# A change to a kernel

A Trainium2 kernel in raw Bass. Each change is traced through the code before it is run; then its result is given, and at the end why.

## The inputs

From the reference program:

~~~python
kernel_name = 'mk_xattn_ffn_d1_seqx_r8_4c5127'
~~~

The reference program's inputs, by name, type and shape:

~~~text
x: float32 [32, 64, 256]
ctx_2048: float32 [32, 64, 256]
L0_xattn_ln_w: float32 [256]
L0_xattn_ln_b: float32 [256]
L0_xattn_wq: float32 [2048, 256]
L0_xattn_wq_scale: float32 []
L0_xattn_q_in_scale: float32 [256]
L0_xattn_wqx: float32 [2048, 256]
L0_xattn_wqx_scale: float32 []
L0_xattn_qx_in_scale: float32 [256]
L0_xattn_wk: float32 [1024, 256]
L0_xattn_wk_scale: float32 []
L0_xattn_k_in_scale: float32 [256]
L0_xattn_wv: float32 [1024, 256]
L0_xattn_wv_scale: float32 []
L0_xattn_v_in_scale: float32 [256]
L0_xattn_w_kv_x: float32 [2048, 256]
L0_xattn_qln_w: float32 [128]
L0_xattn_qln_b: float32 [128]
L0_xattn_kln_w: float32 [128]
L0_xattn_kln_b: float32 [128]
L0_xattn_qxln_w: float32 [128]
L0_xattn_qxln_b: float32 [128]
L0_xattn_kxln_w: float32 [128]
L0_xattn_kxln_b: float32 [128]
L0_xattn_wproj: float32 [256, 4096]
L0_xattn_proj_w_scale: float32 []
L0_xattn_proj_in_scale: float32 []
L0_xattn_proj_smooth: float32 [4096]
L0_ffn_router_w: float32 [256, 8]
L0_ffn_w1: float32 [8, 256, 1024]
L0_ffn_w2: float32 [8, 512, 256]
L0_ffn_w_gate: float32 [256, 1024]
L0_ffn_w_up: float32 [256, 1024]
L0_ffn_w_down: float32 [1024, 256]
~~~

## The kernel

This version passes the check below. Parts that the changes do not touch are left out, as marked.

~~~python
from contextlib import ExitStack
import concourse.bass as bass
from concourse import mybir
F32 = mybir.dt.float32
F16 = mybir.dt.float16
BF16 = mybir.dt.bfloat16
U16 = mybir.dt.uint16
U32 = mybir.dt.uint32
I32 = mybir.dt.int32
ALU = mybir.AluOpType
ACT = mybir.ActivationFunctionType
AX = mybir.AxisListType
RADD = bass.bass_isa.ReduceOp.add
RMAX = bass.bass_isa.ReduceOp.max
P = 128
B, S, H = 32, 64, 256
T = B * S
NT = T // P
KT = H // P
D = 128
NH, G = 16, 8
HPG = NH // G
BANK = 512
HC = BANK // D
NK, NQ, NV = G // HC, NH // HC, G // HC
NN = 3
GU = 4
NG = 2 * (NK + NQ + NV)
KP = 2 * NH
EPS = 1e-5
SCALE = float(D) ** -0.5
# ... lines 32 to 56 left out
def build(nc, x, ctxT, cols, w_all, wprojT,
# ... lines 58 to 60 left out
    with ExitStack() as top:
        def sb(name, shape, dt, stack=top, side=None):
            return stack.enter_context(nc.sbuf_tensor(name, shape, dt, side=side))
        def bank(name, stack=top):
            return stack.enter_context(nc.psum_tensor(name, [P, BANK], F32))
        def sem(name):
            return top.enter_context(nc.semaphore(name))
# ... lines 68 to 91 left out
        dense = top.enter_context(ExitStack())
        xhl = sb("xhl", [P, 2, KT, T], F16, dense, "right")
        xh, xl = xhl[:, 0, :, :], xhl[:, 1, :, :]
        attn = top.enter_context(ExitStack())
# ... lines 96 to 99 left out
        w_hi[0], w_lo[0] = (sb(n, [P, KT, KB * BANK], F16, attn, "right") for n in ("w_hi0", "w_lo0"))
        ctxh = sb("ctxh", [P, NT, KT, P], F16, attn, "right")
        ctxl = sb("ctxl", [P, NT, KT, P], F16, attn, "right")
        w_hi[1], w_lo[1] = (sb(n, [P, KT, KB * BANK], F16, attn, "right") for n in ("w_hi1", "w_lo1"))
# ... lines 104 to 106 left out
        rsm = sb("rsm", [P, KP], F32, attn)
        cout = sb("cout", [P, 1], F32, attn)
        names = ("share_set aT_done aTh_done aTl_done wst_in1 wst_in0 cscaled w16_in0 "
# ... lines 110 to 113 left out
                 "ptev_done pt_done cev_done pv_done catq_done x1_done po_done ssq_done sq_done exp_done rs_done "
# ... lines 115 to 122 left out
        def after(eng, name, count):
            if not (isinstance(count, int) and count <= 0):
                eng.wait_ge(s[name], count)
        def flat(ap):
            return ap.rearrange("p a b -> p (a b)")
        def row(ap, i):
            return flat(ap[:, bass.ds(i, 1), :])
        banks = top.enter_context(ExitStack())
        with ExitStack() as ph:
            cmat = sb("cmat", [P, P], F32, ph)
            xr = sb("xr", [P, 2 * H], F16, ph)
            cmat16 = sb("cmat16", [P, P], F16, ph)
            n2 = sb("n2", [P, H], F32, ph)
            lnT = sb("lnT", [P, KT, P], F32, ph)
            y16 = sb("y16", [P, 2, KT, P], BF16, ph)
            mv = sb("mv", [P, NT, 2], F32, ph)
            st1 = sb("st1", [P, 4, 6], F32, ph)
            var12 = sb("var12", [P, NT], F32, ph)
            rstd12 = sb("rstd12", [P, NT], F32, ph)
            inssq = sb("inssq", [P, 4, KT], F32, ph)
            ssum = sb("ssum", [P, 4], F32, ph)
            half4, shift4, root4, spow, sinv = (sb(n, [P, 4], F32, ph) for n in ("half4", "shift4", "root4", "spow", "sinv"))
            snorm = sb("snorm", [P, 4, KT], F32, ph)
            rin = sb("rin", [P, 4, KT], F32, ph)
            rinr = sb("rinr", [P, 4, KT], F32, ph)
            unit1 = sb("unit1", [P, 5], F32, ph)
            rsmr = sb("rsmr", [P, KP], F32, ph)
            cout1 = sb("cout1", [P, 1], F32, ph)
            wscale = sb("wscale", [P, KT, NG], F32, ph)
            sqsum = sb("sqsum", [P, 9], F32, ph)
            rwsq = sb("rwsq", [P, KT * E], F32, ph)
            csum = sb("csum", [P, 3], F32, ph)
# ... lines 155 to 161 stand in the diff
            root = sb("root", [P, 2, NN, HC], F32, ph)
            rstd = sb("rstd", [P, 2, NN, HC], F32, ph)
            nrm = sb("nrm", [P, NN, BANK], F32, ph)
            kT = sb("kT", [P, 2, GU, P], F32, ph)
            qT = sb("qT", [P, 2, GU * 2, HPG * S], F32, ph)
            v = sb("v", [P, 4, GU, D], F32, ph)
            prob = sb("prob", [P, 2, GU * 2, S], F32, ph)
            mx = sb("mx", [P, 2, GU * 2], F32, ph)
            sm = sb("sm", [P, 2, GU * 2], F32, ph)
            rc = sb("rc", [P, 2, GU * 2], F32, ph)
            probT = sb("probT", [P, 2, GU, P], F32, ph)
            cat16 = sb("cat16", [P, GU * HPG, P], BF16, ph)
            catq = sb("catq", [P, 2, GU * HPG, P], F16, ph)
            b_pj = [bank(f"b_pj{n}", banks) for n in range(2)]
# ... lines 176 to 182 stand in the diff
            def rows16(ap):
                return ap.rearrange("p (h i) -> p h i", i=H)
            def ring(t):
                return t % RING
            w16 = [rows16(catq[:, n, :, :].rearrange("p a b -> p (a b)")) for n in range(2)]
            w16 += [rows16(flat(cat16[:, :, :]).bitcast(F16)), rows16(nst[:, 0:HC * H // 2].bitcast(F16))]
            w32 = [rows16(xhl[:, n // 2, n % 2, :].bitcast(F32)) for n in range(4)]
            v16 = [rows16(p[:, n, :, :].rearrange("p a b -> p (a b)").bitcast(F16))
                   for p in (prob, probT) for n in range(2)]
            cstage = wproj[:, :, :].rearrange("p a b -> p (a b)").bitcast(F32)
            CTX = ((0, 1), (1, 4), (4, 8), (8, 12), (12, NT))
            def ctx_part(ap, n):
                a, b = CTX[n]
                return ap[:, a:b, :, :].rearrange("p t k c -> p (t k c)")
            def ctx_source(n):
                a, b = CTX[n]
                return cstage[:, a * KT * P:b * KT * P]
            b_w = (b_o[0], b_o[1], b_acc)
            b_sum = b_pt
            ORDER = ((0, 1, 2, 3),) * 4
            PARTS = (JK, JQ, JV, JQX)
            PAIR = ((0, 0), (0, 1), (1, 0), (1, 1), (0, 2), (0, 3), (1, 2), (1, 3))
            SLOTS = PAIR + tuple((t, r) for t in range(2, NT) for r in range(4))
            UNITS = tuple((g, n) for g in (0, 1) for n in range(8)) \
                + tuple((g, n) for group in ((2, 3, 4, 5), (0, 1, 6, 7)) for g in (2, 3) for n in group)
            PREP = 7
            ROWS = -5
            SHARED_SLOT = 57
            def group_of(g, m):
                return 8 * (g // 2) + ((g % 2) if m == 0 else 6 + g % 2 if m == 3 else 1 + 2 * (g % 2) + m)
            def is_wide(g, m):
# ... lines 214 to 227 left out
            def wide(ap, n):
                return ap.unsqueeze(2).to_broadcast([P, ap.shape[1], n])
# ... lines 230 to 273 left out
            def pe_project(c):
                def step(pe, N):
# ... lines 276 to 278 left out
                    if c != 1:
                        after(pe, "sq_done", NN * N + max(c - 1, 0))
                    o = b_pj[c % 2][:, :]
                    at = (u, 2 + 2 * u, 3 + 2 * u, 6 + u)[c] * BANK
# ... lines 283 to 295 left out
                    for k in range(KT):
                        for n_, (a, w) in enumerate(terms):
                            x = xq_all[:, ring(i), k, a, :] if isinstance(a, int) else a[:, bass.ds(i, 1), k, :].rearrange("p a t -> p (a t)")
                            last = pe.matmul(o, x, w[kind][:, k, at:at + BANK],
# ... lines 300 to 302 left out
            def pe_transpose(c):
                def step(pe, N):
                    m = NN * N + c
                    pe.wait_ge(s["norm_done"], m + 1)
                    after(pe, "tev_done", m)
                    for hd in range(HC):
                        if c == 0:
                            o = b_tr[:, hd * P:(hd + 1) * P]
                        else:
                            o = b_tr[:, :].rearrange("p (g b h s) -> p g b h s", b=2, h=HPG,
                                                     s=S)[:, hd // HPG, :, hd % HPG, :]
# ... lines 314 to 316 left out
            def pe_scores(pe, N):
                r = SLOTS[N][1]
                pe.wait_ge(s["tev_done"], NN * N + NN)
                after(pe, "sub_done", N)
                for g in range(GU):
                    for b in range(2):
                        for h in range(HPG):
                            rows = slice(h * S, (h + 1) * S)
                            last = pe.matmul(b_sc[rows, (g * 2 + b) * S:(g * 2 + b + 1) * S], qT[:, r % 2, g * 2 + b, rows],
                                             kT[:, r % 2, g, b * S:(b + 1) * S], start=True, stop=True)
# ... lines 327 to 344 left out
            def pe_values(pe, N):
# ... lines 346 to 348 left out
                after(pe, "cev_done", N)
                for g in range(GU):
                    for b in range(2):
                        last = pe.matmul(b_o[b][:, g * P:(g + 1) * P], v[b * S:(b + 1) * S, N % 4, g, :],
                                         probT[b * S:(b + 1) * S, r % 2, g, :], start=True, stop=True)
# ... lines 354 to 361 left out
                    for k in range(KT):
                        last = pe.transpose(b_t[:, a, k, :], xr[:, a * H + k * P:a * H + (k + 1) * P], ident16[:, :])
                last.then_inc(s["t3_done"], 1)
            def pe_route(pe, t):
                pe.wait_ge(s["xh_done"], t + 1)
                if isinstance(t, int) and t >= NT - 2:
                    pe.wait_ge(s["wsc_step"], 6)
                o = flat(b_lg[:, bass.ds(t, 1), :])
                for k in range(KT):
                    pe.matmul(o, xh[:, k, bass.ts(t, P)], rw16[:, k, :], start=(k == 0), stop=False)
                for k in range(KT):
                    last = pe.matmul(o[:, 0:E], xl[:, k, bass.ts(t, P)], rw16[:, k, 0:E], start=False, stop=(k == KT - 1))
                last.then_inc(s["router_done"], 1)
            def out_sum(t):
                return b_acc[:, H:2 * H] if t == 1 else b_acc[:, 0:H]
            def pe_out(pe, N):
                i, r = SLOTS[N]
                pe.wait_ge(s["catq_done"], N + 1)
                if N == 6:
                    pe.wait_ge(s["x1_done"], 1)
                if r == 0 and i >= 2:
                    pe.wait_ge(s["x1_done"], i)
                    for t in {2: (), 3: (0, 1)}.get(i, (i - 2,)):
                        pe_route(pe, t)
                if i == 0:
                    pe.wait_ge(s[f"wproj_in{r}"], 16)
                n = GU * HPG
                for hd in range(n):
                    last = pe.matmul(out_sum(i), catq[:, r % 2, hd, :], wproj[:, r * n + hd, :],
                                     start=(r == 0 and hd == 0 and i != 1), stop=(r == 3 and hd == n - 1),
                                     skip_group_check=(i < 2))
                last.then_inc(s["po_done"], 1)
# ... lines 394 to 403 stand in the diff
                    r = SLOTS[N][1]
                    act.wait_ge(s["proj_done"], 4 * N + c + 1)
                    bk = b_pj[c % 2][:, :]
                    if c < NN:
                        after(act, "norm_done", NN * N + c - 2 * NN + 1)
                        act.activation(raw[:, r % 2, c, :], bk, ACT.Copy).then_inc(s["raw_done"], 1)
                    else:
                        after(act, "pv_done", N - 3)
                        dst = flat(v[:, N % 4, :, :])
                        j = JV if r < 2 else 4
                        act.activation(dst, bk, ACT.Copy, scale=unit[:, j:j + 1]).then_inc(s["raw_done"], 1)
                return step
            def act_tev(c):
                def step(act, N):
                    r = SLOTS[N][1]
                    kind = r // 2
                    act.wait_ge(s["t_done"], NN * N + c + 1)
                    if c == 0:
                        after(act, "sc_done", N - 1)
                    dst = kT[:, r % 2, :, :] if c == 0 else qT[:, r % 2, (c - 1) * 4:c * 4, :]
                    at = C_HLN + 2 * ((HLN_K if c == 0 else HLN_Q) + kind)
                    act.activation(flat(dst), b_tr[:, :], ACT.Identity, scale=col[:, at:at + 1],
                                   bias=col[:, at + 1:at + 2]).then_inc(s["tev_done"], 1)
                return step
            def act_exp(act, N):
                r = SLOTS[N][1]
                act.wait_ge(s["sub_done"], N + 1)
                act.activation(flat(prob[:, r % 2, :, :]), flat(prob[:, r % 2, :, :]), ACT.Exp, scale=SCALE)\
                    .then_inc(s["exp_done"], 1)
            def act_weight_squares(act, N):
                n = N // 2
                if N % 2 == 0 or n >= NPC:
                    return
                act.wait_ge(s["nst_in"], 16 * n + 16)
                act.activation(nst[:, :], nst[:, :], ACT.Square, accum_out=wsum[:, n:n + 1])\
                    .then_inc(s["wsq_done"], 1)
            def act_rows(act, t, part):
                if part == 1:
                    act.wait_ge(s["n3_pool"], t + 1)
                    after(act, "t3_done", t)
                    after(act, "row_out", 16 * t)
                    act.activation(xr[:, 0:H], n3, ACT.Copy, scale=XS).then_inc(s["xnh_done"], 1)
                if part == 2:
                    act.wait_ge(s["t3_done"], t + 1)
                    act.activation(xhl[:, :, :, bass.ts(t, P)], b_t[:, :, :, :], ACT.Copy).then_inc(s["xh_done"], 1)
            def act_ptev(act, N):
                r = SLOTS[N][1]
# ... lines 451 to 463 stand in the diff
                def step(dve, N):
                    r = SLOTS[N][1]
                    m = NN * N + c
                    dve.wait_ge(s["rs_done"], 2 * N + (1 if c == 0 else 2))
                    dve.wait_ge(s["raw_done"], 4 * N + c + 1)
                    after(dve, "t_done", m - NN + 1)
                    dve.tensor_tensor(nrm[:, c, :].rearrange("p (a b) -> p a b", b=D),
                                      raw[:, r % 2, c, :].rearrange("p (a b) -> p a b", b=D),
                                      wide(rstd[:, r % 2, c, :], D), ALU.mult).then_inc(s["norm_done"], 1)
                return step
            def dve_max(dve, N):
                r = SLOTS[N][1]
                sc = b_sc[:, :].rearrange("p (a b) -> p a b", b=S)
                dve.wait_ge(s["sc_done"], N + 1)
                dve.tensor_reduce(mx[:, r % 2, :], sc, axis=AX.X, op=ALU.max).then_inc(s["mx_done"], 1)
            def dve_sub(dve, N):
                r = SLOTS[N][1]
                sc = b_sc[:, :].rearrange("p (a b) -> p a b", b=S)
                dve.wait_ge(s["mx_done"], N + 1)
                after(dve, "pt_done", N - 1)
                dve.tensor_tensor(prob[:, r % 2, :, :], sc, wide(mx[:, r % 2, :], S), ALU.subtract)\
                    .then_inc(s["sub_done"], 1)
            def dve_sum(dve, N):
                r = SLOTS[N][1]
                dve.wait_ge(s["exp_done"], N + 1)
                dve.tensor_reduce(sm[:, r % 2, :], prob[:, r % 2, :, :], axis=AX.X, op=ALU.add).then_inc(s["sum_done"], 1)
            def dve_recip(dve, N):
                r = SLOTS[N][1]
                dve.wait_ge(s["sum_done"], N + 1)
                dve.reciprocal(rc[:, r % 2, :], sm[:, r % 2, :]).then_inc(s["rc_done"], 1)
            def dve_prob(dve, N):
                r = SLOTS[N][1]
                dve.wait_ge(s["rc_done"], N + 1)
                dve.tensor_tensor(prob[:, r % 2, :, :], prob[:, r % 2, :, :], wide(rc[:, r % 2, :], S), ALU.mult)\
                    .then_inc(s["pn_done"], 1)
            def dve_cat(dve, N):
                r = SLOTS[N][1]
# ... lines 501 to 511 stand in the diff
                after(dve, "po_done", N - 1)
                dve.tensor_scalar(flat(catq[:, r % 2, :, :]), flat(cat16[:, :, :]), FP8_MAX * DOWN, -FP8_MAX * DOWN,
                                  ALU.min, ALU.max).then_inc(s["clip_done"], 1)
            def dve_round(dve, N):
                dst = flat(catq[:, SLOTS[N][1] % 2, :, :]).bitcast(U16)
                dve.wait_ge(s["clip_done"], N + 1)
                dve.tensor_scalar(dst, dst, MAGIC, MAGIC, ALU.add, ALU.subtract).then_inc(s["catq_done"], 1)
            def dve_residual(dve, N):
                i, r = SLOTS[N]
                if r != 3:
                    return
                dve.wait_ge(s["po_done"], N + 1)
                xi = flat(x_sb[:, bass.ds(i, 1), :])
                dve.scalar_tensor_tensor(xi, out_sum(i), cout[:, 0:1], xi, ALU.mult, ALU.add)\
                    .then_inc(s["x1_done"], 1)
            def dve_stats(dve, N):
                i, r = SLOTS[N]
                if r == 3:
                    dve.wait_ge(s["x1_done"], i + 1)
                    after(dve, "mv3_done", i)
                    dve.bn_stats(st3[:, :], row(x_sb, i)).then_inc(s["st3_done"], 1)
            def dve_rows(dve, t, part):
                if part == 0:
                    dve.wait_ge(s["st3_done"], t + 1)
                    after(dve, "n3_pool", t)
                    dve.bn_aggr(mv3[:, :], st3[:, :]).then_inc(s["mv3_done"], 1)
                if part == 1:
                    dve.wait_ge(s["xnh_done"], t + 1)
                    dve.scalar_tensor_tensor(xr[:, H:2 * H], n3, XS, xr[:, 0:H], ALU.mult, ALU.subtract)\
                        .then_inc(s["xn_done"], 1)
            def pe_token_T(pe, t, part):
# ... lines 543 to 569 left out
                dve.wait_ge(s["wsc_step"], 5 * n + 1)
                dve.tensor_scalar(wshift[:, at].bitcast(U32), whalf[:, at].bitcast(U32), 1, None, ALU.logical_shift_right)\
                    .then_inc(s["wsc_step"], 1)
                dve.wait_ge(s["wsc_step"], 5 * n + 2)
                dve.tensor_scalar(wroot[:, at].bitcast(U32), wshift[:, at].bitcast(U32), EXPONENT, None, ALU.bitwise_and)\
                    .then_inc(s["wsc_step"], 1)
                dve.wait_ge(s["wsc_step"], 5 * n + 3)
                dve.tensor_scalar(upow[:, at], wroot[:, at], ROOT_UP, None, ALU.mult).then_inc(s["wsc_step"], 1)
                dve.wait_ge(s["wsc_step"], 5 * n + 4)
                dve.reciprocal(ainv[:, at], upow[:, at]).then_inc(s["wsc_step"], 1)
                dve.wait_ge(s["wsc_step"], 5 * n + 5)
                dve.tensor_scalar(wsc[:, at], ainv[:, at], WTOP, None, ALU.mult).then_inc(s["wsc_done"], 1)
            def dve_token_norm(dve, t, part):
                if part:
                    return
                after(dve, "tr_done", t)
                dve.tensor_scalar(n2[:, :], row(x_sb, t), mv[:, bass.ds(t, 1), 0], rstd12[:, bass.ds(t, 1)],
                                  ALU.subtract, ALU.mult).then_inc(s["n2_done"], 1)
            def dve_quantize(dve, t, part):
                M = 4 * t + part
                dst = xq_all[:, ring(t), :, PARTS[part], :]
                dve.wait_ge(s["y_done"], M + 1)
                dve.tensor_scalar(dst, y16[:, part % 2, :, :], FP8_MAX * DOWN, -FP8_MAX * DOWN, ALU.min, ALU.max)\
                    .then_inc(s["q16_done"], 1)
                dve.wait_ge(s["q16_done"], M + 1)
                bits = dst.bitcast(U16)
                dve.tensor_scalar(bits, bits, MAGIC, MAGIC, ALU.add, ALU.subtract).then_inc(s["xq_done"], 1)
            def pool_rstd(q):
                def step(pool, N):
                    r = SLOTS[N][1]
                    kind = r // 2
                    e = 2 * N + q + 1
# ... lines 602 to 608 stand in the diff
                    pool.wait_ge(s["pool_var"], e)
                    pool.tensor_tensor(vareps[:, r % 2, c, :], var[:, r % 2, c, :],
                                       epsc[:, 0:1].unsqueeze(2).to_broadcast(shape), ALU.add).then_inc(s["pool_ve"], 1)
                    pool.wait_ge(s["pool_ve"], e)
                    pool.tensor_tensor(root[:, r % 2, c, :], vareps[:, r % 2, c, :],
                                       neghalf[:, 0:1].unsqueeze(2).to_broadcast(shape), ALU.pow).then_inc(s["pool_pw"], 1)
                    pool.wait_ge(s["pool_pw"], e)
                    after(pool, "norm_done", NN * (N - 2) + (NN if q else 1))
                    pool.tensor_tensor(rstd[:, r % 2, c, :], root[:, r % 2, c, :],
                                       unit[:, j:j + 1].unsqueeze(2).to_broadcast(shape), ALU.mult)\
                        .then_inc(s["rs_done"], 1)
                return step
            def pool_rows(pool, t, part):
                if part:
                    return
                if isinstance(t, int) and t == 0:
                    pool.wait_ge(s["xbuf_zero"], 16 * -(-ET // (TURN - 1)))
                after(pool, "xn_done", t)
                pool.wait_ge(s["mv3_done"], t + 1)
                pool.tensor_tensor(ve3[:, :], mv3[:, 1:2], epsc[:, 0:1], ALU.add).then_inc(s["ve3"], 1)
                pool.wait_ge(s["ve3"], t + 1)
                pool.tensor_tensor(rs3[:, :], ve3[:, :], neghalf[:, 0:1], ALU.pow).then_inc(s["rs3"], 1)
                pool.wait_ge(s["rs3"], t + 1)
                pool.tensor_scalar(n3, x_sb[:, t, :], mv3[:, 0:1], rs3[:, 0:1], ALU.subtract, ALU.mult).then_inc(s["n3_pool"], 1)
            def attention_tensor(pe, tail):
                def weights(g, *units):
                    for n in units:
                        m, k = ORDER[g][n // 2], n % 2
                        if is_wide(g, m):
                            w, mat = w32[wide_index(g, m)], (ident if m == 3 else cmat)
                            pe.wait_ge(s[f"w32_in{wide_index(g, m)}"], 16)
                        else:
# ... lines 641 to 645 left out
                        for hd in range(HC):
                            last = pe.matmul(b_w[u % len(b_w)][:, hd * D:(hd + 1) * D], w[:, hd, k * P:(k + 1) * P],
# ... lines 648 to 663 left out
                run_slots(pe, [
# ... lines 665 to 675 left out
                    (PREP, pe_token_T, "token"),
                    (ROWS, pe_rows, "rows"),
                ], {8: lambda: pe.wait_ge(s["ctxl_done"], len(CTX))}, {
# ... lines 679 to 688 left out
                    (-2, "token"): lambda: (weights(2, 5), weights(3, 2)),
# ... lines 690 to 696 left out
                    (SHARED_SLOT, "project 3"): shared_sums, **tail,
                })
            def attention_scalar(act, tail):
                def high(g, *units):
                    for n in units:
# ... lines 702 to 707 left out
                        act.activation(w_hi[gi // KB][:, k, bass.ts(gi % KB, BANK)], b_w[u % len(b_w)][:, :], ACT.Copy,
                                       scale=wscale[:, k, bass.ds(gi, 1)]).then_inc(s["whi_done"], 1)
                def squares(n):
# ... lines 711 to 718 left out
                    act.activation(part, src, ACT.Square, accum_out=sqsum[:, n:n + 1]).then_inc(s["wsq4_done"], 1)
                def router_squares():
                    act.wait_ge(s["rw_in"], 16)
                    act.activation(rwsq[:, :], flat(rw[:, :, :]), ACT.Square, accum_out=sqsum[:, 8:9])\
# ... lines 723 to 735 left out
                run_slots(act, [
                    (-1, act_weight_squares, "weight squares"),
# ... lines 738 to 749 left out
                    (PREP, act_token, "token"),
                    (PREP, act_token_scaled, "tokens"),
                    (ROWS, act_rows, "rows"),
                ], {}, {
# ... lines 754 to 762 left out
                    (-2, "token"): lambda: (high(2, 5), squares(0)),
                    (-2, "tokens"): lambda: (squares(1), high(3, 2), squares(2)),
                    (-2, "rows"): lambda: (high(3, 3), squares(3)),
                    (-1, "weight squares"): lambda: high(3, 4),
                    (-1, "raw 0"): lambda: (high(3, 5), squares(4)),
                    (-1, "raw 1"): lambda: squares(5),
                    (-1, "square 2"): lambda: (squares(6), squares(7), router_squares()),
                    (-1, "raw 2"): lambda: act_token_scaled(act, 1, 3),
                    (-1, "tokens"): lambda: (high(2, 0), high(2, 1)),
                    (0, "weight squares"): lambda: high(2, 6),
# ... lines 773 to 776 left out
                    (1, "weight squares"): lambda: context_high(1),
# ... lines 778 to 780 left out
                    **tail,
                })
            def attention_vector(dve, tail):
# ... lines 784 to 794 left out
                dve.tensor_scalar(rsm[:, :], rsmr[:, :], DOWN, None, ALU.mult).then_inc(s["small_done"], 1)
# ... lines 796 to 819 left out
                for a, b, j in ((0, 2, JK), (2, 6, JQ), (6, 8, JV), (10, 14, JQX)):
                    dve.tensor_copy(wscale[:, :, a:b], snorm[:, j, :].unsqueeze(2).to_broadcast([P, KT, b - a]))
                dve.wait_ge(s["small_done"], 12)
                dve.scalar_tensor_tensor(unit2[:, 0:4], unit[:, 0:4], 1 / D, unit[:, 0:4], ALU.mult, ALU.mult)\
# ... lines 824 to 832 left out
                def low(g, *units):
                    for n in units:
# ... lines 835 to 837 left out
                        dve.scalar_tensor_tensor(w_lo[gi // KB][:, k, bass.ts(gi % KB, BANK)], b_w[u % len(b_w)][:, :],
                                                 wscale[:, k, bass.ds(gi, 1)], w_hi[gi // KB][:, k, bass.ts(gi % KB, BANK)],
# ... lines 840 to 845 left out
                def context_scale_end():
# ... lines 847 to 863 left out
                    for a in (8, 14):
                        dve.tensor_copy(wscale[:, :, a:a + 2], nsc[:, 0:1].unsqueeze(2).to_broadcast([P, KT, 2]))
                    dve.scalar_tensor_tensor(unit2[:, 4:5], unit[:, 4:5], 1 / D, unit[:, 4:5], ALU.mult, ALU.mult)\
                        .then_inc(s["wscale_done"], 1)
                def router_weights():
                    dve.tensor_scalar(us[:, 4:5], npow[:, 2:3], 1 / (CTOP * XS), None, ALU.mult).then_inc(s["us_done"], 1)
                    dve.tensor_scalar(rw16[:, :, 0:E], rw[:, :, :], nsc[:, 2:3], None, ALU.mult).then_inc(s["ctx_step"], 1)
                    dve.wait_ge(s["ctx_step"], 8)
                    dve.scalar_tensor_tensor(rw16[:, :, E:2 * E], rw[:, :, :], nsc[:, 2:3], rw16[:, :, 0:E],
                                             ALU.mult, ALU.subtract).then_inc(s["rw16_done"], 1)
                def shared_scales():
                    dve.wait_ge(s["wsq_done"], 6)
                    dve.tensor_tensor(wjob[:, 0:2], wsum[:, 0:2], wsum[:, 2:4], ALU.add)
                    dve.tensor_tensor(wjob[:, 2:3], wsum[:, 4:5], wsum[:, 5:6], ALU.add).then_inc(s["wjob_done"], 1)
                def shared_scales_end():
                    dve_scale_chain(dve, 0, slice(0, 3), b_sum[:, 0:3])
                    dve.tensor_scalar(us[:, 0:1], upow[:, 0:1], 1 / (WTOP * XS), None, ALU.mult).then_inc(s["us_done"], 1)
                    dve.tensor_scalar(us[:, 1:2], ainv[:, 0:1], AC, None, ALU.mult).then_inc(s["us_done"], 1)
                    dve.tensor_tensor(us[:, 3:4], upow[:, 0:1], upow[:, 1:2], ALU.mult).then_inc(s["us_done"], 1)
                    dve.wait_ge(s["us_done"], 4)
                    dve.scalar_tensor_tensor(us[:, 2:3], us[:, 3:4], YU, upow[:, 2:3], ALU.mult, ALU.mult)\
                        .then_inc(s["us_done"], 1)
                def context_low(n):
                    dve.wait_ge(s["ctxh_done"], n + 1)
                    dve.scalar_tensor_tensor(ctx_part(ctxl, n), ctx_source(n), nsc[:, 1:2], ctx_part(ctxh, n),
                                             ALU.mult, ALU.subtract).then_inc(s["ctxl_done"], 1)
                statistics(0)
                dve.wait_ge(s["rstd_done"], 1)
                dve_token_norm(dve, 0, 0)
                low(0, 0, 1, 2)
                dve_quantize(dve, 0, 0)
                low(0, 3)
                dve_quantize(dve, 0, 1)
                dve_quantize(dve, 0, 2)
                run_slots(dve, [
                    (PREP, dve_token_norm, "token norm"),
                    (1, dve_max, "max"),
# ... lines 901 to 911 stand in the diff
                    (-1, dve_clip, "clip"),
                    (-2, dve_residual, "residual"),
                    (-2, dve_stats, "stats"),
                    (-1, dve_round, "round"),
                    (PREP, dve_quantize, "tokens"),
                    (ROWS, dve_rows, "rows"),
                ], {}, {
                    (-3, "norm 1"): lambda: dve_token_norm(dve, 1, 0),
                    (-3, "sum"): lambda: (low(0, 4), low(0, 5), low(0, 6), low(0, 7)),
                    (-3, "squares 1"): lambda: (low(1, 0), low(1, 1)),
                    (-3, "norm 0"): lambda: dve_quantize(dve, 0, 3),
                    (-3, "prob"): lambda: (low(1, 2), low(1, 3)),
                    (-2, "max"): lambda: dve_quantize(dve, 1, 0),
                    (-2, "sum"): lambda: (low(1, 4), low(1, 5)),
                    (-2, "squares 1"): lambda: (low(1, 6), low(1, 7), low(2, 2)),
                    (-2, "norm 0"): lambda: (low(2, 3), low(2, 4), low(2, 5)),
                    (-2, "residual"): lambda: (dve_quantize(dve, 1, 1), dve_quantize(dve, 1, 2)),
                    (-1, "token norm"): lambda: low(3, 2),
                    (-1, "max"): lambda: low(3, 3),
                    (-1, "squares 0"): lambda: statistics(1),
                    (-1, "sum"): lambda: (low(3, 4), low(3, 5)),
                    (-1, "norm 0"): lambda: context_scale(),
                    (-1, "prob"): lambda: context_scale_end(),
                    (-1, "stats"): lambda: (low(2, 0), dve_quantize(dve, 1, 3)),
                    (-1, "tokens"): lambda: (low(2, 1), low(2, 6)),
                    (0, "norm 2"): lambda: low(2, 7),
                    (0, "squares 0"): lambda: low(3, 0),
                    (0, "cat"): lambda: (low(3, 1), low(3, 6), low(3, 7)),
                    (0, "stats"): lambda: context_low(0),
                    (1, "max"): lambda: context_low(1),
                    (1, "sum"): lambda: router_weights(),
# ... lines 943 to 945 left out
                    (3, "squares 1"): lambda: statistics(3),
                    (3, "round"): lambda: context_low(4),
                    (SHARED_SLOT - 1, "tokens"): shared_scales, (SHARED_SLOT + 1, "token norm"): shared_scales_end,
                    **tail,
                })
            def attention_gpsimd(pool):
# ... lines 952 to 970 left out
                pool.memset(cmat[:, :], -1.0 / D)
# ... lines 972 to 975 left out
                pool.affine_select(out=cmat[:, :], in_=cmat[:, :], compare_op=ALU.not_equal, fill=1.0 - 1.0 / D, base=0,
# ... lines 977 to 996 left out
        moe = top.enter_context(ExitStack())
# ... lines 998 to 1006 left out
        with ExitStack() as ph:
            NGT = T // BANK
            NF = SF // P
            NS = NGT * NF
            FIRST = 4 * NT - 2
            JOIN = 4 * NT + 4 - FIRST
# ... lines 1013 to 1045 left out
            sg = [sb(f"sg{n}", [P, BANK], F32, ph, "right") for n in range(2)]
            a32 = [sb(f"a32{n}", [P, BANK], F32, ph, "right") for n in range(2)]
            ah = [sb(f"ah{n}", [P, BANK], F16, ph, "right") for n in range(AB)]
            al = [sb(f"al{n}", [P, BANK], F16, ph, "right") for n in range(AB)]
# ... lines 1050 to 1054 left out
            b_g, b_u, b_y = (b_pj[0], b_tr), (b_pj[1], b_sc), b_o
# ... lines 1056 to 1061 left out
            b_ey = [b[:, 0:H] for b in b_o]
            b_rank, b_tot = (b_acc[:, n * P:(n + 1) * P] for n in range(2))
            b_wt = b_acc[:, 0:NJ - 3]
            block = ph.enter_context(nc.Block())
# ... lines 1066 to 1132 left out
            def _(pool):
# ... lines 1134 to 1143 left out
                for slot in range(2):
                    after(pool, "scattered", 16 * NT * slot)
                    pool.tensor_copy(share, score[:, slot, :].unsqueeze(2)).then_inc(s["share_set"], 1)
# ... lines 1147 to 1178 left out
            def _(pe):
# ... lines 1180 to 1259 left out
                def up_part(c, g, f):
                    n = NF * g + f
                    w, b = ((sw[0], b_g), (sw[1], b_u))[c]
                    for k in range(KT):
                        for m, (part, xx) in enumerate(((0, xh), (0, xl), (1, xh))):
                            last = pe.matmul(b[f % 2][:, :], w[part][:, k * SF + f * P:k * SF + (f + 1) * P],
                                             xx[:, k, g * BANK:(g + 1) * BANK],
# ... lines 1267 to 1277 left out
                def first_gate(n):
                    def run():
# ... lines 1280 to 1282 left out
                        if n == 1:
                            pe.wait_ge(s["tev_done"], NN * 4 * NT)
# ... lines 1285 to 1295 left out
                def down(pe, g, f):
                    n = NF * g + f
                    pe.wait_ge(s["al_done"], n + 1)
                    if n == 0:
                        pe.wait_ge(s["wl_done"], 5)
                        pe.wait_ge(s["cev_done"], 4 * NT)
# ... lines 1302 to 1324 left out
                tail = {}
                for n in range(JOIN + 1):
                    tail[FIRST - 1 + n, "project 0"] = first_gate(n)
                    tail[FIRST - 1 + n, "project 1"] = first_up(n)
                tail[FIRST + 3, "project 3"] = downs(0)
                tail[FIRST + 4, "first transposes"] = expert_sums
                tail[FIRST + 4, "project 3"] = downs(1, 2)
                tail[FIRST + 5, "project 3"] = downs(3, 4)
                attention_tensor(pe, tail)
# ... lines 1334 to 1350 left out
            def _(act):
# ... lines 1352 to 1405 left out
                def shared(n):
                    def run():
                        if n == 0:
                            act.wait_ge(s["wsc_done"], 1)
                        act_piece(act, n)
                    return run
                tail = {(FIRST - 3, "tokens"): shared(0), (FIRST - 2, "raw 1"): shared(1), (FIRST - 1, "raw 3"): units_known}
                for n in range(JOIN):
                    tail[FIRST + n, "first eviction" if n else "raw 1"] = lambda n=n: gate(act, 0, n)
                    tail[FIRST + n, "rows"] = lambda n=n: high(act, 0, n)
                for n in range(2, 6):
                    tail[FIRST - 2 + n, "tokens"] = shared(n)
                attention_scalar(act, tail)
# ... lines 1419 to 1436 left out
            def _(dve):
# ... lines 1438 to 1448 left out
                def shared(n):
                    return lambda: dve_piece(dve, n)
# ... lines 1451 to 1464 left out
                def marks():
# ... lines 1466 to 1469 left out
                    e_row = iota_f[:, 0:E].unsqueeze(1).to_broadcast([P, NT, E])
                    for j in range(2):
                        last = dve.tensor_tensor(hot[j], e_row, idxf[:, :, j:j + 1].to_broadcast([P, NT, E]), ALU.is_equal)
# ... lines 1473 to 1498 left out
                def rows():
                    link(dve.tensor_tensor(where, scan[4], scan[0], ALU.subtract))
                    link(dve.tensor_tensor(where2, where, rank, ALU.add))
                    link(dve.tensor_tensor(where3, where2, base2[:, :].unsqueeze(1).to_broadcast([P, NT, E]), ALU.add))
# ... lines 1503 to 1509 left out
                def tiles():
                    past = ehot
                    link(dve.tensor_tensor(past[:, :, :], iota_f[:, :].unsqueeze(2).to_broadcast([P, ET, E]),
                                           escan[3][:, :].unsqueeze(1).to_broadcast([P, ET, E]), ALU.is_ge))
# ... lines 1514 to 1516 left out
                def codes():
# ... lines 1518 to 1524 left out
                    link(dve.tensor_tensor(ehot[:, :, :], iota_f[:, 0:E].unsqueeze(1).to_broadcast([P, ET, E]),
                                           eidx7[:, 0:ET].unsqueeze(2).to_broadcast([P, ET, E]), ALU.is_equal))
# ... lines 1527 to 1539 left out
                def expert_units():
                    for n, tm in ((3, tmp), (4, tmp2)):
                        pw = upow[:, n:3 + 2 * E:2].unsqueeze(1).to_broadcast([P, ET, E])
# ... lines 1543 to 1579 left out
                        dve.wait_ge(s["eh_done"], ET)
                    after(dve, "eal_done", t - 1)
                    dve.scalar_tensor_tensor(a32[n][:, :], b_u[n][:, :], uu[:, t:t + 1], sg[n][:, :],
                                             ALU.mult, ALU.mult).then_inc(s["ea_done"], 1)
                def split(t):
                    n = t % 2
                    dve.wait_ge(s["eah_done"], t + 1)
                    dve.scalar_tensor_tensor(al[n][:, :], a32[n][:, :], 1.0, ah[n][:, :], ALU.mult, ALU.subtract)\
                        .then_inc(s["eal_done"], 1)
                def low_T(t):
                    n = t % 2
                    dve.wait_ge(s["aTh_done"], t + 1)
                    dve.tensor_copy(aTl[n][:, :], b_a[:, 1, :]).then_inc(s["aTl_done"], 1)
                def first_low():
                    dve.wait_ge(s["units_done"], 1)
                    low_x(0)
                def begin():
                    low_x(1)
                    product_x(0)
                def begin_end():
                    split(0)
                    low_x(2)
                    product_x(1)
                    split(1)
                    low_T(0)
                def outputs(dve, g, f):
                    if f == NF - 1:
                        dve.wait_ge(s["ys_done"], NF * g + NF)
                        for t in range(2):
                            xi = x_sb[:, 4 * g + 2 * t:4 * g + 2 * t + 2, :].rearrange("p a d -> p (a d)")
                            dve.scalar_tensor_tensor(xi, b_y[t][:, :], us[:, 2:3], xi, ALU.mult, ALU.add)\
                                .then_inc(s["x2_done"], 1)
# ... lines 1612 to 1618 stand in the diff
                        tail[FIRST + n, "token norm"] = lambda n=n: low(dve, 0, n - 1)
                    tail[FIRST + n, ("prob", "squares 1", "squares 1", "norm 0", "norm 0", "norm 0")[n]] = lambda n=n: product(dve, 0, n)
                for n in range(2, 6):
                    tail[FIRST - 2 + n, "rows"] = shared(n)
                tail[FIRST + 4, "squares 1"] = expert_scales_end
                attention_vector(dve, tail)
                run_slots3(dve, [(-2, outputs, "outputs"), (-1, low, "low"), (0, product, "product"),
                                 (0, weights_low, "weights")], {
                    (7, "product"): choose, (8, "low"): lambda: indices(0), (9, "low"): lambda: indices(1),
                    (9, "product"): marks, (11, "low"): scores, (12, "low"): counts_and_scans,
                    (13, "low"): expert_scans, (14, "low"): rows, (15, "low"): tiles,
                    (16, "low"): codes, (18, "low"): expert_units, (19, "low"): landings,
                    (20, "low"): expert_units_end,
                    (31, "product"): first_low, (32, "low"): begin,
                })
                begin_end()
                for t in range(ET - 3):
                    product_x(t + 2)
                    low_x(t + 3)
                    split(t + 2)
                    low_T(t + 1)
                product_x(ET - 1)
                low_T(ET - 2)
                split(ET - 1)
                low_T(ET - 1)
def kernel(**inputs):
    import numpy as np
    import concourse.bacc as bacc
    from concourse.bass_utils import run_bass_kernel_spmd as run
    def tr(a):
        return np.ascontiguousarray(np.asarray(a).T)
    def columns(name):
# ... lines 1651 to 1662 left out
    w_all = np.concatenate([np.asarray(inputs[a + n]) for n in ("wk", "wq", "wv")]
                           + [kvx[:G * D], np.asarray(inputs[a + "wqx"]), kvx[G * D:]])
    arrays = {
# ... lines 1666 to 1668 left out
        "w_all": np.ascontiguousarray(w_all.reshape(-1, HC, D, H).transpose(0, 2, 1, 3)).reshape(-1, D, HC * H),
# ... lines 1670 to 1686 left out
    return np.ascontiguousarray(r.results[0]["out_0"][:T]).reshape(B, S, H)
~~~

## The check

Each version is built for the chip and then run in the instruction-level simulator with its race detector on. The run must end, and the outputs must be finite and agree with the reference within bounds. A version can fail by a data race, a semaphore race, a deadlock, NaN or inf, wrong values, a read of memory that it has not written, or a refusal by the build. The simulator fills memory that was never written with NaN and refuses most reads of bytes that still belong to an earlier tile.

## Change 1, to the kernel above

~~~diff
--- before.py
+++ after.py
@@ -155,7 +155,7 @@
             half2, shift2, root2, npow, ninv, nsc = (sb(n, [P, 3], F32, ph)
                                                      for n in ("half2", "shift2", "root2", "npow", "ninv", "nsc"))
             raw = sb("raw", [P, 2, NN, BANK], F32, ph)
-            sq = sb("sq", [P, 2, BANK], F32, ph)
+            sq = sb("sq", [P, NN, BANK], F32, ph)
             ssq = sb("ssq", [P, 2, NN, HC], F32, ph)
             var = sb("var", [P, 2, NN, HC], F32, ph)
             vareps = sb("vareps", [P, 2, NN, HC], F32, ph)
@@ -176,7 +176,8 @@
             b_tr = bank("b_tr", banks)
             b_pt = bank("b_pt", banks)
             b_sc = bank("b_sc", banks)
-            b_o = [bank(f"b_o{n}", banks) for n in range(2)]
+            b_oo = banks.enter_context(nc.psum_tensor("b_oo", [P, 2, BANK], F32))
+            b_o = [b_oo[:, n, :] for n in range(2)]
             b_acc = bank("b_acc", banks)
             b_t = b_pt[:, 0:H].bitcast(F16).rearrange("p (a k t) -> p a k t", a=2, k=KT)
             b_lg = b_acc[:, H:H + NT * 2 * E].rearrange("p (t c) -> p t c", c=2 * E)
@@ -394,10 +395,9 @@
             def act_square(c):
                 def step(act, N):
                     r = SLOTS[N][1]
-                    m = NN * N + c
                     act.wait_ge(s["proj_done"], 4 * N + c + 1)
-                    after(act, "ssq_done", m - 1)
-                    act.activation(sq[:, m % 2, :], b_pj[c % 2][:, :], ACT.Square).then_inc(s["sq_done"], 1)
+                    after(act, "ssq_done", 2 * N if c else 2 * N - 1)
+                    act.activation(sq[:, c, :], b_pj[c % 2][:, :], ACT.Square).then_inc(s["sq_done"], 1)
                 return step
             def act_raw(c):
                 def step(act, N):
@@ -451,13 +451,12 @@
                 act.wait_ge(s["pt_done"], N + 1)
                 after(act, "pv_done", N - 1)
                 act.activation(flat(probT[:, r % 2, :, :]), b_pt[:, :], ACT.Copy).then_inc(s["ptev_done"], 1)
-            def dve_squares(c):
+            def dve_squares(a, b):
                 def step(dve, N):
                     r = SLOTS[N][1]
-                    m = NN * N + c
-                    dve.wait_ge(s["sq_done"], m + 1)
+                    dve.wait_ge(s["sq_done"], NN * N + b)
                     after(dve, "rs_done", 2 * N - 2)
-                    dve.tensor_reduce(ssq[:, r % 2, c, :], sq[:, m % 2, :].rearrange("p (a b) -> p a b", b=D),
+                    dve.tensor_reduce(ssq[:, r % 2, a:b, :], sq[:, a:b, :].rearrange("p c (a b) -> p c a b", b=D),
                                       axis=AX.X, op=ALU.add).then_inc(s["ssq_done"], 1)
                 return step
             def dve_norm(c):
@@ -501,11 +500,10 @@
                 n = GU * HPG
                 dve.wait_ge(s["pv_done"], N + 1)
                 after(dve, "clip_done", N)
-                for b in range(2):
-                    last = dve.tensor_tensor(cat16[:, :, b * S:(b + 1) * S],
-                                             b_o[b][:, :].rearrange("p (a b) -> p a b", b=S),
-                                             wide(rsm[:, r * n:(r + 1) * n], S), ALU.mult)
-                last.then_inc(s["cev_done"], 1)
+                smooth = wide(rsm[:, r * n:(r + 1) * n], S).unsqueeze(1).to_broadcast([P, 2, n, S])
+                dve.tensor_tensor(cat16[:, :, :].rearrange("p a (b s) -> p b a s", s=S),
+                                  b_oo[:, :, :].rearrange("p b (a s) -> p b a s", s=S), smooth, ALU.mult)\
+                    .then_inc(s["cev_done"], 1)
             def dve_clip(dve, N):
                 r = SLOTS[N][1]
                 dve.wait_ge(s["cev_done"], N + 1)
@@ -602,7 +600,7 @@
                     j = (4 if kind else JK) if q == 0 else (JQX if kind else JQ)
                     c = slice(1, NN) if q else slice(0, 1)
                     shape = [P, (NN - 1) if q else 1, HC]
-                    pool.wait_ge(s["ssq_done"], NN * N + (NN if q else 1))
+                    pool.wait_ge(s["ssq_done"], 2 * N + (2 if q else 1))
                     pool.tensor_tensor(var[:, r % 2, c, :], ssq[:, r % 2, c, :],
                                        unit2[:, j:j + 1].unsqueeze(2).to_broadcast(shape), ALU.mult)\
                         .then_inc(s["pool_var"], 1)
@@ -901,11 +899,10 @@
                     (2, dve_norm(1), "norm 1"),
                     (1, dve_sub, "sub"),
                     (2, dve_norm(2), "norm 2"),
-                    (3, dve_squares(0), "squares 0"),
+                    (3, dve_squares(0, 1), "squares 0"),
                     (1, dve_sum, "sum"),
-                    (3, dve_squares(1), "squares 1"),
                     (-1, dve_cat, "cat"),
-                    (3, dve_squares(2), "squares 2"),
+                    (3, dve_squares(1, NN), "squares 1"),
                     (1, dve_recip, "recip"),
                     (3, dve_norm(0), "norm 0"),
                     (1, dve_prob, "prob"),
@@ -1612,7 +1609,7 @@
                 def counts_and_scans():
                     counts()
                     tile_scans()
-                tail = {(FIRST - 2, "token norm"): shared(0), (FIRST - 2, "squares 2"): shared(1),
+                tail = {(FIRST - 2, "token norm"): shared(0), (FIRST - 2, "squares 1"): shared(1),
                         (FIRST + 2, "tokens"): expert_scales}
                 for n in range(JOIN):
                     if n:
~~~

### Trace

1. The diff, hunk by hunk.
 - `sq` grows from `[P, 2, BANK]` to `[P, NN, BANK]` F32.
 - One PSUM tensor `b_oo` `[P, 2, BANK]` replaces two bank tensors; `b_o` becomes two views of it.
 - `act_square` writes `sq[:, c, :]` and waits on new `ssq_done` values.
 - `dve_squares(a, b)` reduces a range of `sq`, waits on `sq_done`, and increments `ssq_done` once per call.
 - `dve_cat` becomes one `tensor_tensor` over both banks.
 - `pool_rstd` waits for `2 * N + (2 if q else 1)`.
 - The Vector slot list loses one squares step, and "squares 1" moves behind "cat".
 - One `tail` key changes from "squares 2" to "squares 1".

2. Space. `sq` goes from 2·512·4 = 4096 to 6144 bytes per partition, so growth is 2 KiB. The total cannot be formed, because sizes in the left-out lines are missing. In PSUM, `b_pj` takes 2 banks, `b_tr`, `b_pt` and `b_sc` one each, `b_oo` two and `b_acc` one: 8, as before. Everything ahead of `b_oo` is a whole bank, so its two rows of 2048 bytes start on bank boundaries.

3. Are the `b_o` views legal where handles stood? `b_oo[:, n, :]` is a 2-D view, the form `xh = xhl[:, 0, :, :]` already relies on. The users slice it: `b_o[b][:, g * P:(g + 1) * P]`, `b_w[u % len(b_w)][:, hd * D:(hd + 1) * D]`, `b[:, 0:H] for b in b_o`, `b_y[t][:, :]`. Each matmul output is at most 512 columns inside one bank. The Trainium skill's PSUM page puts the zero region at one 2 KiB bank, so a `start` in one half leaves the other half's accumulation alone. Sharing a name adds no shared bank.

4. `ssq_done` counts. Slot N now contributes two increments: 2N+1 after columns 0:1, 2N+2 after 1:3. These come in order from one Vector queue, for which the PSUM page gives strict FIFO.
 - N=0: Pool waits 1 for q=0 and 2 for q=1.
 - N=30: 61 and 62.
 - N=63: 127 and 128, and 128 is the final value.
 q=0 reads only `slice(0, 1)`, q=1 reads `slice(1, NN)`, so each wait matches what its reader needs. Any other waiter in left-out lines cannot be read.

5. Is `sq` overwritten before it is reduced? `after(act, "ssq_done", 2 * N if c else 2 * N - 1)`.
 - N=0: counts 0 and −1 are skipped; nothing was there before.
 - N=1: c=0 waits 1, which is squares(0,1) of slot 0, the only reader of `sq[:, 0]`. c=1 and c=2 wait 2, which is squares(1,3) of slot 0.
 - N=63: 125 and 126, the same relation.
 The write-after-read is closed for each third.

6. Is `sq` read before it is written? `dve.wait_ge(s["sq_done"], NN * N + b)`: N=0 gives 1 and 3; N=30 gives 91 and 93; N=63 gives 190 and 192 = 3·64. Each Square adds one after its own write, in Scalar queue order. So the 1:3 reduction sees both c=1 and c=2 complete. `ssq[r % 2]` is reused two slots on; `after(dve, "rs_done", 2 * N - 2)` holds until both rstd passes of slot N−2 have finished, and those follow the `ssq` reads by the `pool_var` chain.

7. Shapes of the reduction: input `[P, b−a, 4, 128]`, reduced over the innermost axis, output `ssq[:, r % 2, a:b, :]` = `[P, b−a, 4]`. Eight results for the double case, matching. Both are SBUF F32, legal for the Vector engine.

8. Does the reorder close a cycle? The 1:3 reduction of iteration i sits after cat of slot i−1. The old list also had the c=2 reduction there, and q=1 of Pool waited for it. Scalar's c=2 formerly waited for the c=0 reduction of its own slot; now it waits only for slot N−1. c=1 needed 3N, all of slot N−1, before; now 2N, the same event. c=0 waits for an earlier event than before. `pe_project` depends on `sq_done`, not on `ssq_done`, so no new edge leads from the moved reduction to the `pv_done` that cat needs for slot i−1.

9. Hooks keyed "squares 1" move behind "cat". In iterations −3 and −2 there is no cat slot, and the low units stay between "sum" and "norm 0". Iteration 0 has a "cat" hook but no printed "squares 1" hook, so the order of `low` units is kept. `statistics(3)` at iteration 3 moves behind cat of slot 2; its body is not printed.

10. Tail, with FIRST = 62 and JOIN = 6. `product` n=1 and n=2 run at iterations 63 and 64 under "squares 1", now after cat of slots 62 and 63. Could cat's `pv_done` wait need that product? `b_g` and `b_u` each have two banks, so a product releases the up matmul two units later, in a later iteration's "project 1". The printed `pe_values` waits are `cev_done`, plus left-out ones; those matmuls use `b_o`, `v` and `probT`, none touched by product. The key at iteration 60, (FIRST−2, "squares 1"), does not collide with 63, 64 or 66. Its place in the list is where "squares 2" stood, so `shared(1)` keeps its position.

11. The merged cat, with n = 4·2 = 8 and S = 64. Output `cat16` viewed `p b a s` has steps 64, 128, 1; input `b_oo` has steps 512, 64, 1; `smooth` has steps 0, 1, 0. All are `[P, 2, 8, 64]`. At b=1, a=3, s=5 the output is column 3·128+64+5 and the input bank 1 column 197, scaled by `rsm[r·8+3]`: the same element as the old b=1 instruction. Is the pattern too deep? The skill's Vector operand page calls the layout three 3-D patterns; there are three dimensions past the partition. One operand is in PSUM, the other in SBUF, and the output is SBUF BF16. The advanced-details page says one instruction may read several PSUM banks.

12. Ordering of that read. It waits `pv_done` N+1, covering both banks' values. `after(pe, "cev_done", N)` stops the next `pe_values` until the single instruction completes, so neither bank is written meanwhile. `clip_done` N protects `cat16`, and clip still waits `cev_done` N+1. Formerly the increment hung on the second of two instructions; now it covers everything itself.

13. Weighing. Counts, buffers, shapes and bank ownership agree at the first, middle and last trips. The riskiest new access is the two-bank read in `dve_cat`, closed by `pv_done` N+1 and by PE's wait on `cev_done` N. What remains is 2 KiB of SBUF and left-out users of renamed labels. The forecast is a pass.

Verdict before the run: it passes the check (chance of passing: 85 in 100).

### Result

The version passed the check. It also gave the right result on a Trainium2 chip.

## Why change 1 passed

A near version deadlocked:

~~~text
DeadlockException: Deadlock detected!
simulate(): machine quiescent with 22 timeline(s) still parked — deadlock:
  core 0 I-1563: parked on SemWait { wait: SyncWait { sync_type: semaphore, id: 186, ant_name: Some("mv3_done"), wait_mode: sem_ge_imm, wait_value: Some(15), wait_reg: None }, receive_overhead_ns: 35 }
  core 0 I-16145: parked on SemWait { wait: SyncWait { sync_type: semaphore, id: 137, ant_name: Some("t_done"), wait_mode: sem_ge_imm, wait_value: Some(191), wait_reg: None }, receive_overhead_ns: 8 }
[cut]
~~~

From that version to this one:

~~~diff
--- before.py
+++ after.py
@@ -1610,5 +1610,5 @@
                     counts()
                     tile_scans()
-                tail = {(FIRST - 2, "token norm"): shared(0), (FIRST - 2, "squares 2"): shared(1),
+                tail = {(FIRST - 2, "token norm"): shared(0), (FIRST - 2, "squares 1"): shared(1),
                         (FIRST + 2, "tokens"): expert_scales}
                 for n in range(JOIN):
~~~

The easiest break is a hook left on a label that no longer exists. The change takes "squares 2" out of the Vector slot list; the list now holds "squares 0" and `(3, dve_squares(1, NN), "squares 1")`. Vector's second shared weight piece hung on the old label. The line that keeps it is `(FIRST - 2, "squares 1"): shared(1)`: FIRST is 62, so at iteration 60 the label exists, and it stands where "squares 2" stood, so `dve_piece(dve, 1)` is still issued at the same point.

The near version differs in this key alone. It built and then hung, so the unmatched key was likely dropped in silence (`run_slots` is not printed). Vector then never issues piece 1, while Scalar's own `shared(1)` stays under "raw 1". One parked wait fits a stalled Vector: `mv3_done` 15 matches Pool's `mv3_done` wait at t=14, fed by Vector's `dve_rows`; the other, `t_done` 191, matches `act_tev` at N=63, c=1, waiting for a transpose that PE has not issued. Which wait stops Vector first is not visible: 22 timelines parked, the list is cut, and the piece bodies are left out.

The rest holds by the code: `ssq_done` gets two increments a slot against `2 * N + (2 if q else 1)`, and `dve_cat` waits `pv_done` N+1 before its read of both banks.

The trace in hindsight. The forecast was right. Step 10 decided it: "Its place in the list is where "squares 2" stood, so `shared(1)` keeps its position." It did not say that the old key would match no label and lose the piece, which is the risk the near version shows. The recounts agree: FIRST 62 and JOIN 6; `ssq_done` ends at 128 and `sq_done` at 192; column 197 of bank 1 is element a=3, s=5. The result settles for this version that the extra 2 KiB fits, that the two-bank Vector read is accepted, and that `statistics(3)` and the products may stand behind cat. Steps 2, 4, 9 and 10 met left-out sizes, waiters, bodies and waits.

To carry over. When a change removes or renames a step label in a slot list, match every hook key against the new labels: here a stale key built without complaint, and the run then deadlocked.
